# A change to a kernel

A Trainium2 kernel in raw Bass. Each change is traced through the code before it is run; then its result is given, and at the end why.

## The inputs

From the reference program:

~~~python
kernel_name = 'mk_cond_seq_d2_seqx_r8_4e81e3'
~~~

The reference program's inputs, by name, type and shape:

~~~text
x: float32 [2, 512, 144]
cond_1152: float32 [2, 144]
L0_cond_w_adaln: float32 [144, 864]
L0_cond_b_adaln: float32 [864]
L0_cond_w_qkv: float32 [144, 432]
L0_cond_b_qkv: float32 [432]
L0_cond_w_proj: float32 [144, 144]
L0_cond_b_proj: float32 [144]
L0_cond_w_gate: float32 [144, 4]
L0_cond_w1: float32 [4, 144, 576]
L0_cond_b1: float32 [4, 576]
L0_cond_w2: float32 [4, 576, 144]
L0_cond_b2: float32 [4, 144]
L1_cond_w_qkv: float32 [144, 432]
L1_cond_b_qkv: float32 [432]
L1_cond_w_proj: float32 [144, 144]
L1_cond_b_proj: float32 [144]
L1_cond_w_fc1: float32 [144, 576]
L1_cond_b_fc1: float32 [576]
L1_cond_w_fc2: float32 [576, 144]
L1_cond_b_fc2: float32 [144]
L1_cond_w_ada: float32 [144, 864]
L1_cond_b_ada: float32 [864]
~~~

## The kernel

This version passes the check below. Parts that the changes do not touch are left out, as marked.

~~~python
from contextlib import ExitStack
import concourse.bass as bass
from concourse import mybir
F32 = mybir.dt.float32
BF16 = mybir.dt.bfloat16
I32 = mybir.dt.int32
ALU = mybir.AluOpType
ACT = mybir.ActivationFunctionType
AX = mybir.AxisListType
P = 128
B, N, C = 2, 512, 144
NT = N // P
NH, HD = 16, 9
CR = C - P
E, HID = 4, 4 * C
CH = E * HID // P
E2 = E // 2
CHH = CH // 2
CH1 = -(-HID // P)
QKV = 3 + NT // 2
L = 2
EPS = 1e-6
SCALE = HD ** -0.5
PARTS = 3
PAIRS = PARTS * PARTS * HD
MROW = PAIRS
MPARTS = 2
SROWS = MROW + MPARTS
G = 4
HG = NH // G
UNIT_LEAD = 6
OW = 32
STACK = {0: ((0, 2), (16, 1), (32, 0)), 1: ((49, 1), (65, 0)), 2: ((82, 0),)}
BIAS_ROWS = (48, 81, 98)
ROWS = 99
MASK1, MASK2 = 49, 82
WCOLS = {}
_at = 0
for _name, _n in (("qkv0", 3 * C), ("proj0", C), ("gate", E), ("w1", E * HID),
                  ("qkv1", 3 * C), ("proj1", C), ("fc1", HID)):
    WCOLS[_name] = (_at, _n)
    _at += _n
WN = _at
def schedule():
    s = [("ada", 0, 0), ("ln", 0, 0), ("ada", 0, 1), ("ada", 0, 2), ("turn", 0, 0, "a"), ("ada", 1, 0),
         ("ln", 0, 1), ("qkv", 0, 0, 0, QKV), ("ada", 1, 1), ("ada", 1, 2), ("turn", 0, 1, "a"), ("qkv", 0, 1, 0, QKV)]
    s += [("max", 0, u) for u in range(UNIT_LEAD)]
    for l in range(L):
        n0 = B * l
        after = {(4, 3): [("osplit", l, 0)], (5, 0): [("turn", l, 0, "a")], (5, 2): [("proj", l, 0), ("ln", l, 2)],
                 (7, 0): [("turn", l, 0, "b")]}
        if l == 0:
            after[7, 1] = [("gate", 0)]
        else:
            after[0, 3] = [("turn", l, 1, "a")]
            after[1, 0] = [("qkv", l, 1, 0, 1)]
            after[1, 1] = [("qkv", l, 1, 1, 2)]
            after[1, 2] = [("qkv", l, 1, 2, 3)]
            after[1, 3] = [("qkv", l, 1, 3, QKV)]
        for g in range(B * HG):
            for k in range(NT):
                s += [("slot", n0, g, k)] + after.get((g, k), [])
        s += [("tail", n0, 0), ("tail", n0, 1), ("tail", n0, 2), ("osplit", l, 1)]
        if l == 0:
            s += [("fc1", 0, 0, 0, CHH), ("turn", 0, 1, "a"), ("fc2", 0, 0, 0, 2), ("proj", 0, 1), ("ln", 0, 3),
                  ("fc2", 0, 0, 2, NT), ("fc1", 0, 1, 0, CHH), ("turn", 0, 1, "b"), ("fc2", 0, 1, 0, 2),
                  ("gate", 1), ("fc2", 0, 1, 2, NT)]
            s += [("ln", 1, 0), ("fc1", 1, 0, 0, CHH), ("turn", 1, 0, "a"), ("fc2", 1, 0, 0, 2),
                  ("qkv", 1, 0, 0, QKV), ("fc2", 1, 0, 2, NT), ("fc1", 1, 1, 0, 5), ("max", B, 0),
                  ("fc1", 1, 1, 5, 7), ("max", B, 1), ("fc1", 1, 1, 7, CHH)]
            for j in range(NT):
                s += [("max", B, 2 + j), ("fc2", 1, 1, j, j + 1)]
            s += [("ln", 1, 1)]
        else:
            s += [("mlp1", 0, 0, 0, 1), ("turn", 1, 1, "a"), ("proj", 1, 1), ("ln", 1, 3), ("mlp1", 0, 0, 1, CH1),
                  ("mlp2", 0), ("turn", 1, 1, "b"), ("mlp1", 1, 0, 0, CH1), ("mlp2", 1)]
    return s
SCHED = schedule()
LATE0, LATE1 = 10, 6
PIECES = (((0, G), (G, 2 * G), (2 * G, NH)), tuple((h, h + G) for h in range(0, NH, G)))
PIECES_AT = (((0, 1), (0, 3), (1, 1), (1, 3)), ((2, 0), (2, 1), (2, 3), (3, 1)))
def pieces_after(stage):
    if stage[0] == "qkv" and stage[2] == 0 and stage[4] == QKV:
        return [(B * stage[1], piece) for piece in range(len(PIECES[0]))]
    if stage[0] == "slot" and stage[2:] in PIECES_AT[stage[1] // B]:
        return [(stage[1] + 1, PIECES_AT[stage[1] // B].index(stage[2:]))]
    return []
def unit_of(stage):
    u = stage[2] if stage[0] == "max" else NT * stage[2] + stage[3] + UNIT_LEAD if stage[0] == "slot" else None
    return u if u is not None and u < B * NH else None
def tiles_of(stage):
    return stage[3:5] if stage[0] == "max" and len(stage) > 3 else (0, NT)
def turns_pair(stage):
    if stage[0] not in ("max", "slot") or tiles_of(stage)[1] < NT:
        return None
    u = stage[2] if stage[0] == "max" else NT * stage[2] + stage[3] + UNIT_LEAD
    return (NH * stage[1] + u) // 2 - 1 if u % 2 == 0 and 2 <= u <= B * NH else None
def m_landed(pair):
    return (pair % 4, 16 * (pair // 4 + 1)) if 2 * pair < NH else (pair % 4, 16 * ((pair - NH // 2) // 4 + 1))
def finishes(stage):
    if stage[0] == "slot" and stage[2]:
        return stage[2] - 1, stage[3]
    if stage[0] == "tail":
        return B * HG - 1, stage[2]
    return None, None
def banks_used(stage):
    kind, s, t = stage[0], 0, 0
    if kind == "ada":
        t = B if stage[1:] == (0, 0) else 1
    elif kind == "turn":
        t = 2
    elif kind == "qkv":
        t = stage[4] - stage[3]
    elif kind == "proj":
        s = NT // 2
    elif kind == "gate":
        s = 1
    elif kind in ("fc1", "mlp1"):
        t = stage[4] - stage[3]
    elif kind == "fc2":
        s = E2 * (stage[4] - stage[3])
    elif kind == "mlp2":
        s = NT
    if kind == "slot":
        t += G
    u = unit_of(stage)
    if u is not None:
        s += tiles_of(stage)[1] - tiles_of(stage)[0]
    if turns_pair(stage) is not None:
        t += 1
    if finishes(stage)[1] == 2:
        s += 1
    return s, t
S_AT, T_AT = [0], [0]
# ... lines 135 to 138 left out
WHERE = {}
for _i, _stage in enumerate(SCHED):
    WHERE[_stage] = _i
PAIR_STAGE = [i for i, stage in enumerate(SCHED) if turns_pair(stage) is not None]
def pair_turned(pair):
    return T_AT[PAIR_STAGE[pair] + 1]
def tile_used(i):
    _, l, b, buf = SCHED[i]
    if buf == "b":
        return max(j for j, s in enumerate(SCHED)
                   if j > i and (s[:2] == ("fc1" if l == 0 else "mlp1", b)))
    first = min(j for j, s in enumerate(SCHED) if j > i and s[0] in ("qkv", "proj"))
    return max(j for j, s in enumerate(SCHED) if s[:3] == SCHED[first][:3])
BACK_STAGE = [i for i, stage in enumerate(SCHED) if finishes(stage)[1] == 2]
def turned_back(gn):
    return S_AT[BACK_STAGE[gn] + 1]
def scores_ended(n):
    n0, b = n - n % B, n % B
    return T_AT[WHERE[("slot", n0, HG * (b + 1) - 1, NT - 1)]] + G
def hidden_parts(e):
    lo, parts = (e % E2) * HID, []
    while lo < (e % E2 + 1) * HID:
        hi = min((lo // P + 1) * P, (e % E2 + 1) * HID)
        parts.append((lo // P, lo % P, lo % P + hi - lo))
        lo = hi
    return parts
def added_before(i):
    same = [j for j in range(i) if SCHED[j][0] == "fc2" and SCHED[j][1] == SCHED[i][1] and
            SCHED[j][3] < SCHED[i][4] and SCHED[i][3] < SCHED[j][4]]
    return same[-1] + 1 if same else i
def turned_at(i):
    kind, b = SCHED[i][0], SCHED[i][2 if SCHED[i][0] in ("qkv", "proj") else 1]
    buf = "a" if kind in ("qkv", "proj") else "b"
    return T_AT[max(j for j in range(i) if SCHED[j][0] == "turn" and SCHED[j][2:] == (b, buf)) + 1]
def hidden_made(i, c):
    for j in range(i - 1, -1, -1):
        if SCHED[j][0] in ("fc1", "mlp1") and SCHED[j][3] <= c < SCHED[j][4]:
            return T_AT[j] + c - SCHED[j][3] + 1
def build(nc, t, out):
    ctx = ExitStack()
    with ctx:
        def sb(name, shape, dt=F32):
            return ctx.enter_context(nc.sbuf_tensor(name, shape, dt))
        def sem(name):
            return ctx.enter_context(nc.semaphore(name))
        banks = [ctx.enter_context(nc.psum_tensor(f"bank{i}", [P, 512], F32)) for i in range(8)]
        S_BANKS, T_BANKS, O_BANKS = banks[0:3], banks[3:6], banks[6:8]
        NS, NTB = len(S_BANKS), len(T_BANKS)
        qk_dram = nc.dram_tensor("qk_parts", (B * L, 2, PARTS, HD * NH, N), BF16, kind="Internal").ap()
        mod_dram = nc.dram_tensor("modulation", (L, 3, B, 2, C), F32, kind="Internal").ap()
# ... lines 189 to 193 left out
        before = sb("before", [P, E, E])
        wqkv = [sb(f"wqkv{l}", [P, 3 * C]) for l in range(L)]
# ... lines 196 to 203 left out
        wstk = sb("wstk", [ROWS, WN], BF16)
# ... lines 205 to 214 left out
        mod = [sb(f"mod{l}", [P, B, 6, C]) for l in range(L)]
        x = sb("x", [P, B, NT, C])
        hN = sb("hN", [P, NT, C])
        stN = sb("stN", [P, NT, 100], BF16)
        rest = sb("rest", [P, NT, CR])
        oN = [sb(f"oN{b}", [P, NT, C]) for b in range(B)]
        hT = {"a": [sb("hTa", [P, N])] * B, "b": [sb(f"hTb{b}", [P, N]) for b in range(B)]}
        hS = {"a": [sb("hSa", [ROWS, N], BF16)] * B, "b": [sb(f"hSb{b}", [ROWS, N], BF16) for b in range(B)]}
        Qs = [sb(f"Qs{b}", [P, NH, N], BF16) for b in range(B)]
        Ks = [sb(f"Ks{b}", [P, NH, N], BF16) for b in range(B)]
        Va = [sb(f"Va{b}", [P, NT, NH, OW]) for b in range(B)]
        prob = sb("prob", [P, 2 * G * N])
        probs = prob[:, :].rearrange("p (k g n) -> p k g n", k=2, g=G)
        oT = sb("oT", [P, 2, N])
        nmax = sb("nmax", [P, 2, 2 * NT])
        mpart = sb("mpart", [P, 2, MPARTS, 2 * NT], BF16)
        mT = sb("mT", [MPARTS * 2 * NT, 2, P], BF16)
        rec = sb("rec", [P, NT, G])
        big = sb("big", [P, CHH * N])
        hmid = big[:, :].rearrange("p (c n) -> p c n", n=N)
        wraw = big[0:ROWS, 0:WN]
# ... lines 236 to 259 left out
        ld_c = sem("ld_c")
        ld_ada = [sem(f"ld_ada{l}") for l in range(L)]
        ld_qkv = sem("ld_qkv")
        ld_raw = [sem("ld_raw0"), sem("ld_raw1")]
        ld_w = [sem(f"ld_w{l}") for l in range(L)]
        c_ready = sem("c_ready")
        ones_ready = sem("ones_ready")
        ones_in = sem("ones_in")
        v_ready = [sem(f"v_ready{b}") for b in range(B)]
        s_full, s_free = sem("s_full"), sem("s_free")
        t_full, t_free = sem("t_full"), sem("t_free")
        silu_exp = sem("silu_exp")
        silu_done = sem("silu_done")
# ... lines 273 to 284 left out
        m_in = [sem(f"m_in{i}") for i in range(4)]
# ... lines 286 to 296 left out
        def _(sp):
            def row(v):
                return v.rearrange("(a n) -> a n", a=1)
# ... lines 300 to 328 left out
            for i, stage in enumerate(SCHED):
# ... lines 330 to 341 left out
                for n, piece in pieces_after(stage):
                    b, parts = n % B, qk_dram[n]
                    sp.wait_ge(qk_out[n], 4 * 16)
                    if n >= B:
                        sp.wait_ge(t_full, scores_ended(n - B))
                    lo, hi = PIECES[b][piece]
                    cols, done = slice(lo * N, hi * N), qk_in[n][piece]
                    src = parts[1].rearrange("j (d h) n -> d j (h n)", h=NH)[:, :, cols]
                    for i_ in range(PARTS):
                        r = HD * PARTS * i_
                        sp.dma_start(Ks[b][r:r + HD * PARTS, lo:hi, :], src).then_inc(done, 16)
                    src = parts[0].rearrange("i (d h) n -> (i d) (h n)", h=NH)[:, cols]
                    for j in range(PARTS):
                        sp.dma_start(Qs[b][j:PAIRS:PARTS, lo:hi, :], src).then_inc(done, 16)
                if stage[0] == "ada" and stage[1:] != (0, 0):
                    _, l, part = stage
                    sp.wait_ge(t_free, T_AT[i + 1])
                    sp.dma_start(mod_dram[l, part], mod_row[l, part]).then_inc(mod_out, 16)
                if stage == ("max", 0, UNIT_LEAD - 1):
                    sp.wait_ge(mod_out, 16 * (3 * L - 1))
                if stage[0] == "slot" and late:
                    done, place, source = late.pop(0)
                    sp.dma_start(place, source).then_inc(done, 16)
                pair = turns_pair(stage)
                if pair is not None and 2 * pair < NH:
                    n, h = 2 * pair // NH, 2 * pair % NH
                    sp.wait_ge(t_free, T_AT[i + 1])
                    sp.dma_start(Qs[n % B][MROW:SROWS, h:h + 2, :], mT[:, pair % 2, :]).then_inc(m_in[pair % 4], 16)
        @block.gpsimd
        def _(pool):
            G_ = nc.gpsimd
# ... lines 373 to 394 left out
            def link(ins):
                step[0] += 1
                ins.then_inc(pool_step, 1)
                pool.wait_ge(pool_step, step[0])
            def split_weights(a, n):
                raw, stk = wraw[:, a:a + n], wstk[:, a:a + n]
                link(G_.tensor_copy(stk, raw))
                link(G_.tensor_scalar(stk, stk, mask1[0:ROWS, 0:1], 0.0, ALU.mult, ALU.add))
                link(G_.tensor_tensor(raw, raw, stk, ALU.add))
                link(G_.tensor_copy(stk, raw))
                link(G_.tensor_scalar(stk, stk, mask2[0:ROWS, 0:1], 0.0, ALU.mult, ALU.add))
                return G_.tensor_tensor(stk, raw, stk, ALU.add)
# ... lines 407 to 445 left out
        def _(dve):
            V = nc.vector
            step = [0]
            def signal(ins):
                step[0] += 1
                ins.then_inc(dve_step, 1)
                return step[0]
            def link(ins):
                dve.wait_ge(dve_step, signal(ins))
            def take(at):
                dve.wait_ge(s_full, at + 1)
                return S_BANKS[at % NS]
            turn_stages = [i for i, stage in enumerate(SCHED) if stage[0] == "turn"]
            prepared = [0]
            def natural_free():
                if prepared[0]:
                    dve.wait_ge(t_full, T_AT[turn_stages[prepared[0] - 1] + 1])
                prepared[0] += 1
# ... lines 464 to 481 left out
            def heads_innermost(l):
                a = WCOLS[f"qkv{l}"][0]
                for src, dst in ((wqkv[l][:, :], wqk[l][:, :]), (wstk[:, a:a + 3 * C], wqk_stk[l][:, :])):
                    for w in range(2):
                        ins = V.tensor_copy(dst[:, w * P:(w + 1) * P].rearrange("p (d h) -> p d h", h=NH),
                                      src[:, w * C:(w + 1) * C].rearrange("p (h d) -> p d h", d=HD)[:, 0:HD - 1, :])
                    ins = V.tensor_copy(dst[:, 2 * P:2 * C], src[:, HD - 1:2 * C:HD])
                ins.then_inc(w_ready, 1)
            def norm(bs, l, b, shift, scale, amid=True):
                for c in range(B)[bs]:
                    for k in range(NT):
                        ins = V.bn_stats(stats[:, c, k, :], x[:, c, k, :])
                done = signal(ins)
                yield
                dve.wait_ge(dve_step, done)
                for c in range(B)[bs]:
                    for k in range(NT):
                        ins = V.bn_aggr(mv[:, c, k, :], stats[:, c, k, :])
                done = signal(ins)
                yield
                dve.wait_ge(dve_step, done)
                natural_free()
                def centre(tiles):
                    for k in tiles:
                        ins = V.scalar_tensor_tensor(hN[:, k, :], x[:, b, k, :], mv[:, b, k, 0:1],
                                                     mod[l][:, b, scale, :], ALU.subtract, ALU.mult)
                    return ins
                done = signal(V.tensor_scalar(var[:, bs, :], mv[:, bs, :, 1], EPS, None, ALU.add))
                yield
                dve.wait_ge(dve_step, done)
                r, bits = rs[:, bs, :], rs[:, bs, :].bitcast(I32)
                done = signal(V.tensor_single_scalar(bits, var[:, bs, :].bitcast(I32), 1, ALU.arith_shift_right))
                yield
                dve.wait_ge(dve_step, done)
                done = signal(V.tensor_scalar(bits, bits, -1.0, float(0x5F3759DF), ALU.mult, ALU.add))
                yield
                dve.wait_ge(dve_step, done)
                for newton in range(3):
                    if amid:
                        centre([newton])
                    done = signal(V.tensor_tensor(nw[:, bs, 0, :], r, r, ALU.mult))
                    yield
                    dve.wait_ge(dve_step, done)
                    if amid and newton == 1:
                        centre([3])
                    done = signal(V.scalar_tensor_tensor(nw[:, bs, 1, :], nw[:, bs, 0, :], -0.5, var[:, bs, :],
                                                         ALU.mult, ALU.mult))
                    yield
                    dve.wait_ge(dve_step, done)
                    done = signal(V.scalar_tensor_tensor(r, nw[:, bs, 1, :], 1.5, r, ALU.add, ALU.mult))
                    yield
                    dve.wait_ge(dve_step, done)
                if not amid:
                    dve.wait_ge(t_free, T_AT[WHERE[("ada", 0, 0)] + 1])
                    done = signal(centre(range(NT)))
                    yield
                    dve.wait_ge(dve_step, done)
                yield from norm_end(l, b, shift)
            def norm_end(l, b, shift):
                for k in range(NT):
                    ins = V.scalar_tensor_tensor(hN[:, k, :], hN[:, k, :], rs[:, b, k:k + 1], mod[l][:, b, shift, :],
                                                 ALU.mult, ALU.add)
                done = signal(ins)
                yield
                dve.wait_ge(dve_step, done)
                yield from split_stack(hN[:, :, P:C])
            def norm_again(l, b, shift, scale):
                natural_free()
                for k in range(NT):
                    ins = V.scalar_tensor_tensor(hN[:, k, :], x[:, b, k, :], mv[:, b, k, 0:1], mod[l][:, b, scale, :],
                                                 ALU.subtract, ALU.mult)
                done = signal(ins)
                yield
                dve.wait_ge(dve_step, done)
                yield from norm_end(l, b, shift)
            beside = []
            def advance():
                while beside:
                    if next(beside[0], "ended") != "ended":
                        return
                    beside.pop(0)
            def finish():
                while beside:
                    advance()
            def split_max_first(pair, s_at):
                if pair >= 2:
                    dve.wait_ge(t_full, pair_turned(pair - 2))
                dve.wait_ge(s_free, s_at)
                V.tensor_copy(mpart[:, pair % 2, 0, :], nmax[:, pair % 2, :]).then_inc(m_first, 1)
            def split_max_second(pair):
                dve.wait_ge(m_first, pair + 1)
                V.tensor_tensor(mpart[:, pair % 2, 1, :], nmax[:, pair % 2, :], mpart[:, pair % 2, 0, :],
                                ALU.subtract).then_inc(m_split, 1)
            def gate_rows(l, b, gate, tiles):
                return mod[l][:, b, gate, :].unsqueeze(1).to_broadcast([P, tiles, C])
            def split_chunk(n, c, copied):
                rows = (P, P, 2 * NH)[c]
                f, q = qkf[n][0:rows, c, :], qkp[n]
                dve.wait_ge(t_free, copied)
                done = signal(V.tensor_tensor(f, f, q[0:rows, c, 0, :], ALU.subtract))
                yield
                dve.wait_ge(dve_step, done)
                done = signal(V.tensor_copy(q[0:rows, c, 1, :], f))
                yield
                dve.wait_ge(dve_step, done)
                V.tensor_tensor(q[0:rows, c, 2, :], f, q[0:rows, c, 1, :], ALU.subtract).then_inc(qk_split, 1)
            def add_experts(b):
                done = signal(V.tensor_tensor(y[:, :, :], y[:, :, :], gate_rows(0, b, 5, NT), ALU.mult))
                yield
                dve.wait_ge(dve_step, done)
                done = signal(V.tensor_tensor(x[:, b], x[:, b], y[:, :, :], ALU.add))
                yield
                dve.wait_ge(dve_step, done)
            def add_mlp(b, read):
                dve.wait_ge(s_free, read)
                done = signal(V.tensor_tensor(y[:, :, :], y[:, :, :], gate_rows(1, b, 5, NT), ALU.mult))
                yield
                dve.wait_ge(dve_step, done)
                V.tensor_tensor(x[:, b], x[:, b], y[:, :, :], ALU.add).then_inc(x_ready, 1)
            V.memset(onesb, 1.0).then_inc(ones_ready, 1)
            for r in BIAS_ROWS:
                V.memset(stN[:, :, r:r + 1], 1.0)
            V.memset(ones[:, :], 1.0)
            V.memset(siluBr[:, :, :], 1.0)
            link(V.memset(Va[0][:, :, :, :], 0.0))
            V.memset(Va[0][:, :, :, HD:HD + 1], 1.0).then_inc(v_ready[0], 1)
            for i, stage in enumerate(SCHED):
                kind, s_at = stage[0], S_AT[i]
                if kind == "ada":
                    if stage[1:] == (0, 0):
# ... lines 612 to 637 left out
                elif kind == "turn":
                    finish()
                    if prepared[0] == 1:
                        dve.wait_ge(ld_qkv, 16)
                        dve.wait_ge(w_split, 1)
                        heads_innermost(0)
                elif kind == "qkv":
                    _, l, b, first, last = stage
                    n = B * l + b
                    chunks = [c for c in range(3) if first <= c < last]
                    if n == B * L - 1:
                        for c in chunks:
                            beside.append(split_chunk(n, c, T_AT[i] + c - first + 1))
                        continue
                    finish()
                    chunks = [split_chunk(n, c, T_AT[i] + c + 1) for c in chunks]
                    for part in range(PARTS):
# ... lines 655 to 748 left out
                if u is not None:
                    pair, odd = (NH * stage[1] + u) // 2, u % 2
                    half = pair % 2
                    for k in range(*tiles_of(stage)):
                        bank = take(s_at + k - tiles_of(stage)[0])
                        V.tensor_reduce(nmax[:, half, odd * NT + k:odd * NT + k + 1], bank[:, :], AX.X, ALU.max,
                                        negate=True).then_inc(s_free, 1)
                        if k == 0 and not odd and u:
                            split_max_first(pair - 1, s_at)
                        elif k == 1 and not odd and u:
                            split_max_second(pair - 1)
                        else:
                            advance()
                            if stage[1] and u < B * NH // 2:
                                advance()
                if turns_pair(stage) is not None and u is None:
                    split_max_first(turns_pair(stage), s_at)
                    split_max_second(turns_pair(stage))
                g, k = finishes(stage)
                if k == 1 and kind == "tail":
                    gn = HG * stage[1] + g
                    dve.wait_ge(p_used, NT * (gn + 1))
                    dve.wait_ge(s_full, turned_back(gn - 2))
                    V.tensor_copy(oT[:, gn % 2, :], O_BANKS[gn % 2][:, :]).then_inc(o_copied, 1)
                if k == 2:
                    b, hg = g // HG, g % HG
# ... lines 775 to 778 left out
                    V.tensor_tensor(dst, o[:, :, :, 0:HD], rec[:, :, :].unsqueeze(3).to_broadcast([P, NT, G, HD]),
                                    ALU.mult).then_inc(s_free, 1)
                    dve.wait_ge(s_free, at + 1)
        @block.scalar
        def _(act):
            A = nc.scalar
            last_use = {}
            def take(at):
                act.wait_ge(t_full, at + 1)
                return T_BANKS[at % NTB]
# ... lines 789 to 796 left out
            for i, stage in enumerate(SCHED):
# ... lines 798 to 828 left out
                elif kind == "qkv":
# ... lines 830 to 837 left out
                    if n == B + 1 and first == 0:
                        act.wait_ge(s_full, S_AT[WHERE[("fc2", 1, 1, NT - 1, NT)] + 1])
                    for c in range(first, last):
                        bank = take(t_at + c - first)
                        if c < 3:
                            rows = (P, P, 2 * NH)[c]
                            A.activation(qkf[n][0:rows, c, :], bank[0:rows, :], ACT.Copy)
                            A.activation(qkp[n][0:rows, c, 0, :], bank[0:rows, :], ACT.Copy).then_inc(t_free, 1)
                            continue
                        if c == 3 and n < B:
                            act.wait_ge(v_ready[n], 1)
                        elif c == 3:
                            act.wait_ge(p_used, NT * HG * (n - 1))
                        k = c - 3
                        A.activation(Va[b][:, 2 * k:2 * k + 2, :, 0:HD],
                                     bank[:, 0:2 * C].rearrange("p (t h d) -> p t h d", t=2, d=HD),
                                     ACT.Copy).then_inc(t_free, 1)
                elif kind == "gate":
                    b = stage[1]
                    act.wait_ge(logit_ready, b + 1)
                    if b:
                        act.wait_ge(cw_ready, b)
                    A.activation(gex[:, :, :], lg[:, :, :], ACT.Exp).then_inc(gate_exp, 1)
                elif kind in ("fc1", "mlp1"):
                    lo, hi = stage[3:5]
                    prev = [j for j in range(i) if SCHED[j][0] in ("fc2", "mlp2")]
                    if prev and lo == 0:
                        act.wait_ge(s_full, S_AT[prev[-1] + 1])
                    if stage[:2] == ("mlp1", 0) and lo == 0:
                        act.wait_ge(qk_out[B * L - 1], 4 * 16)
                    if kind == "fc1" and stage[1:] == (0, 0, 0, CHH):
                        act.wait_ge(w_split, 4)
                    for c in range(lo, hi):
                        rows = P if kind == "fc1" else min(P, HID - c * P)
                        bank = take(t_at + c - lo)
                        A.activation(hmid[0:rows, c, :], bank[0:rows, :], ACT.Gelu_apprx_tanh).then_inc(t_free, 1)
                if kind == "slot":
                    _, n0, g, k = stage
                    done = NT * (HG * n0 + g) + k
                    if g == 0 and k == 0:
                        act.wait_ge(qk_out[n0], 4 * 16)
                    for j in range(G):
                        bank = take(t_at + j)
                        if done >= 2 and j == 0:
                            act.wait_ge(p_used, done - 1)
                        A.activation(probs[:, k % 2, j, :], bank[:, :], ACT.Exp, scale=SCALE).then_inc(t_free, 1)
                pair = turns_pair(stage)
                if pair is not None:
                    if pair >= 2:
                        at, count = m_landed(pair - 2)
                        act.wait_ge((m_in if 2 * (pair - 2) < NH else m_pool)[at], count)
                    bank = take(T_AT[i + 1] - 1)
                    A.activation(mT[:, pair % 2, :], bank[0:MPARTS * 2 * NT, 0:P // 2].bitcast(BF16), ACT.Copy)\
                        .then_inc(t_free, 1)
                g, k = finishes(stage)
                if k == 1 and kind == "slot":
                    gn = HG * stage[1] + g
                    act.wait_ge(p_used, NT * (gn + 1))
                    if gn >= 2:
                        act.wait_ge(s_full, turned_back(gn - 2))
                    A.activation(oT[:, gn % 2, :], O_BANKS[gn % 2][:, :], ACT.Copy).then_inc(o_copied, 1)
            for n, (b, tiles) in enumerate(((0, slice(0, NT)), (1, slice(0, NT // 2)), (1, slice(NT // 2, NT)))):
                act.wait_ge(x_ready, n + 1)
                act.dma_start(out[b].rearrange("(t p) c -> p t c", p=P)[:, tiles, :],
                              x[:, b, tiles, :]).then_inc(stored, 16)
            act.wait_ge(stored, 16 * 3)
        @block.tensor
        def _(pe):
            M = nc.tensor
            turns = [0]
            from_attention = set()
            def fill_s(at):
                if at >= NS:
                    pe.wait_ge(s_free, at - NS + 1)
                return S_BANKS[at % NS]
            def fill_t(at):
                if at >= NTB:
                    pe.wait_ge(t_free, at - NTB + 1)
                return T_BANKS[at % NTB]
            def stacked(name, lo, hi):
                a, _ = WCOLS[name]
                return wstk[:, a + lo:a + hi]
            def second(n0, g, k):
                gn = HG * n0 + g
                b, h0 = g // HG, G * (g % HG)
                if k == 0 and gn >= 2:
                    pe.wait_ge(o_copied, gn - 1)
                pe.wait_ge(t_free, T_AT[WHERE[("slot", n0, g, k)]] + G)
                for j in range(G):
                    ins = M.matmul(O_BANKS[gn % 2][OW * j:OW * (j + 1), :], Va[b][:, k, h0 + j, :],
                                   probs[:, k % 2, j, :], start=(k == 0), stop=(k == NT - 1), skip_group_check=True)
                ins.then_inc(p_used, 1)
            for i, stage in enumerate(SCHED):
# ... lines 931 to 961 left out
                elif kind == "qkv":
# ... lines 963 to 966 left out
                    pe.wait_ge(w_ready, 1 + l)
                    pe.wait_ge(*((ld_qkv, 16) if l == 0 else (ld_w[1], 16 * LATE1)))
                    for c, lo, cols in ((0, 0, P), (1, P, P), (2, 2 * P, 2 * NH)):
                        if first <= c < last:
                            bank = fill_t(t_at + c - first)
                            M.matmul(bank[0:cols, :], wqk[l][:, lo:lo + cols], h[:, :], start=True, stop=False)
                            pe.wait_ge(t_free, turned)
                            M.matmul(bank[0:cols, :], wqk_stk[l][:, lo:lo + cols], s[:, :],
                                     start=False, stop=True).then_inc(t_full, 1)
                    for k2 in range(max(first - 3, 0), last - 3):
                        bank = fill_t(t_at + 3 + k2 - first)
                        for k in range(2):
                            at = slice((2 * k2 + k) * P, (2 * k2 + k + 1) * P)
                            M.matmul(bank[:, k * C:(k + 1) * C], h[:, at], wqkv[l][:, 2 * C:3 * C],
                                     start=True, stop=False)
                            ins = M.matmul(bank[:, k * C:(k + 1) * C], s[:, at], stacked(f"qkv{l}", 2 * C, 3 * C),
                                           start=False, stop=True)
                        ins.then_inc(t_full, 1)
                elif kind == "proj":
                    _, l, b = stage
                    h, s = hT["a"][b], hS["a"][b]
                    turned = turned_at(i)
                    pe.wait_ge(t_free, turned - 1)
                    pe.wait_ge(w_split, 2 if l == 0 else 4)
                    pe.wait_ge(ld_w[l], 16 * (LATE1 if l else LATE0))
                    for k2 in range(NT // 2):
                        bank = fill_s(s_at + k2)
                        for k in range(2):
                            at = slice((2 * k2 + k) * P, (2 * k2 + k + 1) * P)
                            M.matmul(bank[:, k * C:(k + 1) * C], h[:, at], wproj[l][:, :], start=True, stop=False)
                            if k2 == 0 and k == 0:
                                pe.wait_ge(t_free, turned)
                            ins = M.matmul(bank[:, k * C:(k + 1) * C], s[:, at], stacked(f"proj{l}", 0, C),
                                           start=False, stop=True)
                        ins.then_inc(s_full, 1)
                elif kind == "gate":
                    b = stage[1]
# ... lines 1004 to 1043 left out
                elif kind == "mlp2":
                    for k in range(NT):
                        bank = fill_s(s_at + k)
                        for c in range(CH1):
                            rows = min(P, HID - c * P)
                            if k == 0:
                                pe.wait_ge(t_free, hidden_made(i, c))
                            ins = M.matmul(bank[:, 0:C], hmid[0:rows, c, k * P:(k + 1) * P], wfc2[0:rows, c, :],
                                           start=(c == 0), stop=(c == CH1 - 1))
                        ins.then_inc(s_full, 1)
                u = unit_of(stage)
                first, last = tiles_of(stage)
                for k4 in range(NT):
                    if u is not None and first <= k4 < last:
                        n, h_ = stage[1] + u // NH, u % NH
                        b = n % B
                        for piece, (lo, _) in enumerate(PIECES[b]):
                            if k4 == 0 and h_ == lo:
                                pe.wait_ge(qk_in[n][piece], 16 * 2 * PARTS)
                        bank = fill_s(s_at + k4 - first)
                        M.matmul(bank[:, :], Qs[b][0:MROW, h_, k4 * P:(k4 + 1) * P], Ks[b][0:MROW, h_, :],
                                 start=True, stop=True).then_inc(s_full, 1)
                    if kind == "slot":
                        _, n0, g, k = stage
                        b, h0 = g // HG, G * (g % HG)
                        if n0 == 0 and g == 0 and k == 0 and k4 == 0:
                            pe.wait_ge(ones_in, 16 * B)
                        if k == 0 and k4 % 2 == 0:
                            pair = (NH * n0 + G * g + k4) // 2
                            at, count = m_landed(pair)
                            pe.wait_ge((m_in if 2 * pair < NH else m_pool)[at], count)
                        bank = fill_t(t_at + k4)
                        M.matmul(bank[:, :], Ks[b][0:SROWS, h0 + k4, k * P:(k + 1) * P], Qs[b][0:SROWS, h0 + k4, :],
                                 start=True, stop=True).then_inc(t_full, 1)
                if kind == "slot" and (g or k):
                    second(n0, *((g, k - 1) if k else (g - 1, NT - 1)))
# ... lines 1080 to 1095 left out
def kernel(**inputs):
# ... lines 1097 to 1102 left out
    for name, value in inputs.items():
        a = _np.ascontiguousarray(value)
        arrays[f"in_{name}_dram"] = a
        args[name] = nc.dram_tensor(f"in_{name}_dram", a.shape, _mybir.dt.from_np(a.dtype),
                                    kind="ExternalInput").ap()
    out = nc.dram_tensor("out_0_dram", (B, N, C), F32, kind="ExternalOutput").ap()
# ... lines 1109 to 1112 left out
~~~

## The check

Each version is built for the chip and then run in the instruction-level simulator with its race detector on. The run must end, and the outputs must be finite and agree with the reference within bounds. A version can fail by a data race, a semaphore race, a deadlock, NaN or inf, wrong values, a read of memory that it has not written, or a refusal by the build. The simulator fills memory that was never written with NaN and refuses most reads of bytes that still belong to an earlier tile. The race detector takes semaphore waits and drains, with what follows from them, as order. Queue order serves between TensorE's matmuls and transposes, except in the row-tile case below; on another engine it does not order a compute instruction's write after an earlier compute instruction's read, whatever the distance. It also counts as data races, when nothing orders them, two engines on one PSUM bank and 32-partition quadrant, reads included; two matmuls from different row tiles of one tiling mode into one bank and quadrant; and two Pool instructions in which different Q7 cores both read or both write the same 16 partitions, the cores being counted from each operand's start partition. A wait on an engine's compute instruction covers its earlier compute instructions. Most reads of SBUF or PSUM bytes last written under another tensor's name are refused, padding included.

## Change 1, to the kernel above

~~~diff
--- before.py
+++ after.py
@@ -43,20 +43,25 @@
 WN = _at
 def schedule():
     s = [("ada", 0, 0), ("ln", 0, 0), ("ada", 0, 1), ("ada", 0, 2), ("turn", 0, 0, "a"), ("ada", 1, 0),
-         ("ln", 0, 1), ("qkv", 0, 0, 0, QKV), ("ada", 1, 1), ("ada", 1, 2), ("turn", 0, 1, "a"), ("qkv", 0, 1, 0, QKV)]
-    s += [("max", 0, u) for u in range(UNIT_LEAD)]
+         ("ln", 0, 1), ("qkv", 0, 0, 0, 3), ("early", 0), ("qkv", 0, 0, 3, QKV), ("emax", 0, 0), ("early", 1),
+         ("emax", 0, 1), ("turn", 0, 1, "a"), ("emax", 0, 2), ("ada", 1, 1), ("emax", 0, 3), ("mturn", 0), ("mturn", 1)]
+    s += [("emax", 1, 0), ("ada", 1, 2)] + [("emax", 1, k) for k in range(1, NT)]
     for l in range(L):
         n0 = B * l
         after = {(4, 3): [("osplit", l, 0)], (5, 0): [("turn", l, 0, "a")], (5, 2): [("proj", l, 0), ("ln", l, 2)],
                  (7, 0): [("turn", l, 0, "b")]}
         if l == 0:
             after[7, 1] = [("gate", 0)]
+            after[0, 0] = [("qkv", l, 1, 0, 1)]
+            after[0, 1] = [("qkv", l, 1, 1, 2)]
+            after[0, 2] = [("qkv", l, 1, 2, 3)]
+            after[0, 3] = [("qkv", l, 1, 3, QKV)]
         else:
-            after[0, 3] = [("turn", l, 1, "a")]
-            after[1, 0] = [("qkv", l, 1, 0, 1)]
-            after[1, 1] = [("qkv", l, 1, 1, 2)]
-            after[1, 2] = [("qkv", l, 1, 2, 3)]
-            after[1, 3] = [("qkv", l, 1, 3, QKV)]
+            after[0, 2] = [("turn", l, 1, "a")]
+            after[0, 3] = [("qkv", l, 1, 0, 1)]
+            after[1, 0] = [("qkv", l, 1, 1, 2)]
+            after[1, 1] = [("qkv", l, 1, 2, 3)]
+            after[1, 2] = [("qkv", l, 1, 3, QKV)]
         for g in range(B * HG):
             for k in range(NT):
                 s += [("slot", n0, g, k)] + after.get((g, k), [])
@@ -65,8 +70,8 @@
             s += [("fc1", 0, 0, 0, CHH), ("turn", 0, 1, "a"), ("fc2", 0, 0, 0, 2), ("proj", 0, 1), ("ln", 0, 3),
                   ("fc2", 0, 0, 2, NT), ("fc1", 0, 1, 0, CHH), ("turn", 0, 1, "b"), ("fc2", 0, 1, 0, 2),
                   ("gate", 1), ("fc2", 0, 1, 2, NT)]
-            s += [("ln", 1, 0), ("fc1", 1, 0, 0, CHH), ("turn", 1, 0, "a"), ("fc2", 1, 0, 0, 2),
-                  ("qkv", 1, 0, 0, QKV), ("fc2", 1, 0, 2, NT), ("fc1", 1, 1, 0, 5), ("max", B, 0),
+            s += [("ln", 1, 0), ("fc1", 1, 0, 0, CHH - 1), ("turn", 1, 0, "a"), ("fc1", 1, 0, CHH - 1, CHH),
+                  ("qkv", 1, 0, 0, QKV), ("fc2", 1, 0, 0, NT), ("fc1", 1, 1, 0, 5), ("max", B, 0),
                   ("fc1", 1, 1, 5, 7), ("max", B, 1), ("fc1", 1, 1, 7, CHH)]
             for j in range(NT):
                 s += [("max", B, 2 + j), ("fc2", 1, 1, j, j + 1)]
@@ -78,9 +83,10 @@
 SCHED = schedule()
 LATE0, LATE1 = 10, 6
 PIECES = (((0, G), (G, 2 * G), (2 * G, NH)), tuple((h, h + G) for h in range(0, NH, G)))
-PIECES_AT = (((0, 1), (0, 3), (1, 1), (1, 3)), ((2, 0), (2, 1), (2, 3), (3, 1)))
+PIECES_AT = (((1, 1), (1, 3), (2, 1), (2, 3)), ((1, 3), (2, 0), (2, 2), (3, 0)))
+EARLY = 6
 def pieces_after(stage):
-    if stage[0] == "qkv" and stage[2] == 0 and stage[4] == QKV:
+    if stage[0] == "qkv" and stage[2] == 0 and stage[3] == 0:
         return [(B * stage[1], piece) for piece in range(len(PIECES[0]))]
     if stage[0] == "slot" and stage[2:] in PIECES_AT[stage[1] // B]:
         return [(stage[1] + 1, PIECES_AT[stage[1] // B].index(stage[2:]))]
@@ -91,6 +97,8 @@
 def tiles_of(stage):
     return stage[3:5] if stage[0] == "max" and len(stage) > 3 else (0, NT)
 def turns_pair(stage):
+    if stage[0] == "mturn":
+        return stage[1]
     if stage[0] not in ("max", "slot") or tiles_of(stage)[1] < NT:
         return None
     u = stage[2] if stage[0] == "max" else NT * stage[2] + stage[3] + UNIT_LEAD
@@ -103,6 +111,8 @@
     if stage[0] == "tail":
         return B * HG - 1, stage[2]
     return None, None
+def early_heads(group):
+    return range(G * group, min(G * (group + 1), EARLY))
 def banks_used(stage):
     kind, s, t = stage[0], 0, 0
     if kind == "ada":
@@ -111,6 +121,10 @@
         t = 2
     elif kind == "qkv":
         t = stage[4] - stage[3]
+    elif kind == "early":
+        t = 2
+    elif kind == "emax":
+        s = len(early_heads(stage[1]))
     elif kind == "proj":
         s = NT // 2
     elif kind == "gate":
@@ -218,7 +232,8 @@
         stN = sb("stN", [P, NT, 100], BF16)
         rest = sb("rest", [P, NT, CR])
         oN = [sb(f"oN{b}", [P, NT, C]) for b in range(B)]
-        hT = {"a": [sb("hTa", [P, N])] * B, "b": [sb(f"hTb{b}", [P, N]) for b in range(B)]}
+        hTb = sb("hTb", [P, B, N])
+        hT = {"a": [sb("hTa", [P, N])] * B, "b": [hTb[:, b, :] for b in range(B)]}
         hS = {"a": [sb("hSa", [ROWS, N], BF16)] * B, "b": [sb(f"hSb{b}", [ROWS, N], BF16) for b in range(B)]}
         Qs = [sb(f"Qs{b}", [P, NH, N], BF16) for b in range(B)]
         Ks = [sb(f"Ks{b}", [P, NH, N], BF16) for b in range(B)]
@@ -226,6 +241,10 @@
         prob = sb("prob", [P, 2 * G * N])
         probs = prob[:, :].rearrange("p (k g n) -> p k g n", k=2, g=G)
         oT = sb("oT", [P, 2, N])
+        wearly = sb("wearly", [P, 2, 2, P])
+        wearly_stk = Qs[1][:, :, :].rearrange("p h n -> p (h n)")[0:ROWS, NH * N - 4 * P:NH * N]\
+            .rearrange("p (s w c) -> p s w c", s=2, w=2)
+        qk_early = (oT, hTb)
         nmax = sb("nmax", [P, 2, 2 * NT])
         mpart = sb("mpart", [P, 2, MPARTS, 2 * NT], BF16)
         mT = sb("mT", [MPARTS * 2 * NT, 2, P], BF16)
@@ -263,6 +282,7 @@
         ld_raw = [sem("ld_raw0"), sem("ld_raw1")]
         ld_w = [sem(f"ld_w{l}") for l in range(L)]
         c_ready = sem("c_ready")
+        early_ready = sem("early_ready")
         ones_ready = sem("ones_ready")
         ones_in = sem("ones_in")
         v_ready = [sem(f"v_ready{b}") for b in range(B)]
@@ -357,13 +377,13 @@
                     _, l, part = stage
                     sp.wait_ge(t_free, T_AT[i + 1])
                     sp.dma_start(mod_dram[l, part], mod_row[l, part]).then_inc(mod_out, 16)
-                if stage == ("max", 0, UNIT_LEAD - 1):
+                if stage == ("emax", 1, NT - 1):
                     sp.wait_ge(mod_out, 16 * (3 * L - 1))
                 if stage[0] == "slot" and late:
                     done, place, source = late.pop(0)
                     sp.dma_start(place, source).then_inc(done, 16)
                 pair = turns_pair(stage)
-                if pair is not None and 2 * pair < NH:
+                if pair is not None and 2 * pair < NH and stage[0] != "mturn":
                     n, h = 2 * pair // NH, 2 * pair % NH
                     sp.wait_ge(t_free, T_AT[i + 1])
                     sp.dma_start(Qs[n % B][MROW:SROWS, h:h + 2, :], mT[:, pair % 2, :]).then_inc(m_in[pair % 4], 16)
@@ -487,6 +507,14 @@
                                       src[:, w * C:(w + 1) * C].rearrange("p (h d) -> p d h", d=HD)[:, 0:HD - 1, :])
                     ins = V.tensor_copy(dst[:, 2 * P:2 * C], src[:, HD - 1:2 * C:HD])
                 ins.then_inc(w_ready, 1)
+            def heads_early():
+                a = WCOLS["qkv0"][0]
+                for src, dst in ((wqkv[0][:, :], wearly), (wstk[:, a:a + 3 * C], wearly_stk)):
+                    for w in range(2):
+                        ins = V.tensor_copy(dst[:, :, w, :].rearrange("p s (j r) -> p s j r", j=G)[:, :, :, 0:HD],
+                                            src[:, w * C:w * C + 2 * G * HD]
+                                            .rearrange("p (s j d) -> p s j d", j=G, d=HD))
+                ins.then_inc(early_ready, 1)
             def norm(bs, l, b, shift, scale, amid=True):
                 for c in range(B)[bs]:
                     for k in range(NT):
@@ -602,6 +630,8 @@
             for r in BIAS_ROWS:
                 V.memset(stN[:, :, r:r + 1], 1.0)
             V.memset(ones[:, :], 1.0)
+            V.memset(wearly[:, :, :, :], 0.0)
+            V.memset(wearly_stk[:, :, :, :], 0.0)
             V.memset(siluBr[:, :, :], 1.0)
             link(V.memset(Va[0][:, :, :, :], 0.0))
             V.memset(Va[0][:, :, :, HD:HD + 1], 1.0).then_inc(v_ready[0], 1)
@@ -641,11 +671,18 @@
                         dve.wait_ge(ld_qkv, 16)
                         dve.wait_ge(w_split, 1)
                         heads_innermost(0)
+                        heads_early()
+                elif kind == "emax":
+                    _, group, k = stage
+                    for h in early_heads(group):
+                        bank = take(s_at + h - G * group)
+                        V.tensor_reduce(nmax[:, h // 2 % 2, h % 2 * NT + k:h % 2 * NT + k + 1], bank[:, :], AX.X,
+                                        ALU.max, negate=True).then_inc(s_free, 1)
                 elif kind == "qkv":
                     _, l, b, first, last = stage
                     n = B * l + b
                     chunks = [c for c in range(3) if first <= c < last]
-                    if n == B * L - 1:
+                    if b:
                         for c in chunks:
                             beside.append(split_chunk(n, c, T_AT[i] + c - first + 1))
                         continue
@@ -759,7 +796,8 @@
                             split_max_second(pair - 1)
                         else:
                             advance()
-                            if stage[1] and u < B * NH // 2:
+                            if u < B * NH // 2:
+                                advance()
                                 advance()
                 if turns_pair(stage) is not None and u is None:
                     split_max_first(turns_pair(stage), s_at)
@@ -852,6 +890,10 @@
                         A.activation(Va[b][:, 2 * k:2 * k + 2, :, 0:HD],
                                      bank[:, 0:2 * C].rearrange("p (t h d) -> p t h d", t=2, d=HD),
                                      ACT.Copy).then_inc(t_free, 1)
+                elif kind == "early":
+                    for w in range(2):
+                        bank = take(t_at + w)
+                        A.activation(qk_early[stage[1]][:, w, :], bank[:, :], ACT.Copy).then_inc(t_free, 1)
                 elif kind == "gate":
                     b = stage[1]
                     act.wait_ge(logit_ready, b + 1)
@@ -889,6 +931,10 @@
                     bank = take(T_AT[i + 1] - 1)
                     A.activation(mT[:, pair % 2, :], bank[0:MPARTS * 2 * NT, 0:P // 2].bitcast(BF16), ACT.Copy)\
                         .then_inc(t_free, 1)
+                    if kind == "mturn":
+                        act.wait_ge(t_free, T_AT[i + 1])
+                        act.dma_start(Qs[0][MROW:SROWS, 2 * pair:2 * pair + 2, :], mT[:, pair % 2, :])\
+                            .then_inc(m_in[pair % 4], 16)
                 g, k = finishes(stage)
                 if k == 1 and kind == "slot":
                     gn = HG * stage[1] + g
@@ -982,6 +1028,23 @@
                             ins = M.matmul(bank[:, k * C:(k + 1) * C], s[:, at], stacked(f"qkv{l}", 2 * C, 3 * C),
                                            start=False, stop=True)
                         ins.then_inc(t_full, 1)
+                elif kind == "early":
+                    pe.wait_ge(early_ready, 1)
+                    pe.wait_ge(t_free, turned_at(WHERE[("qkv", 0, 0, 0, 3)]))
+                    for w in range(2):
+                        bank = fill_t(t_at + w)
+                        M.matmul(bank[:, :], wearly[:, stage[1], w, :], hT["a"][0][:, :], start=True, stop=False)
+                        M.matmul(bank[:, :], wearly_stk[:, stage[1], w, :], hS["a"][0][:, :], start=False, stop=True)\
+                            .then_inc(t_full, 1)
+                elif kind == "emax":
+                    _, group, k = stage
+                    pe.wait_ge(t_free, T_AT[WHERE[("early", group)] + 1])
+                    qk = qk_early[group]
+                    for h in early_heads(group):
+                        j = h - G * group
+                        rows = slice(P // G * j, P // G * j + HD)
+                        M.matmul(fill_s(s_at + j)[:, :], qk[rows, 0, k * P:(k + 1) * P], qk[rows, 1, :],
+                                 start=True, stop=True).then_inc(s_full, 1)
                 elif kind == "proj":
                     _, l, b = stage
                     h, s = hT["a"][b], hS["a"][b]
@@ -1058,7 +1121,7 @@
                         n, h_ = stage[1] + u // NH, u % NH
                         b = n % B
                         for piece, (lo, _) in enumerate(PIECES[b]):
-                            if k4 == 0 and h_ == lo:
+                            if k4 == 0 and (h_ == lo or n == 0 and h_ == EARLY and lo < EARLY):
                                 pe.wait_ge(qk_in[n][piece], 16 * 2 * PARTS)
                         bank = fill_s(s_at + k4 - first)
                         M.matmul(bank[:, :], Qs[b][0:MROW, h_, k4 * P:(k4 + 1) * P], Ks[b][0:MROW, h_, :],
~~~

### Trace

**Step 1. Diff inventory.**
- `schedule`: qkv(0,0) becomes (0,3) and (3,QKV); adds `early`, `emax`, `mturn`; qkv(0,1) is cut into four stages after slots (0,0)..(0,3). Layer 1 moves one slot earlier; the fc1/fc2 around turn(1,0,"a") are regrouped.
- `PIECES_AT`, `EARLY`, `pieces_after`, `turns_pair`, `early_heads`, `banks_used`: indices and bank counts.
- `hTb` becomes one tensor. `wearly` (2048 bytes per partition) is new; `wearly_stk` is the last 512 bf16 columns of `Qs[1]`; `qk_early = (oT, hTb)`. Semaphore `early_ready` is new.
- SP: the `mod_out` wait moves; `mturn` pairs leave SP.
- DVE: `heads_early`, two memsets, emax reductions, `if b:` deferred splitting, more `advance`.
- ACT: early copies and the mturn DMA. PE: early, emax and the `qk_in` condition.

**Step 2. Counts.** emax(0,k) uses 4 S banks and emax(1,k) uses 2, so mturn 0 has `s_at` = 16 and slot(0,0) has 16+8 = 24. early uses T = 2 and mturn T = 1. Pairs: mturn gives 0 and 1; slot(0,0) has u = 6, giving pair 2. The last layer-0 slot gives u = 37 and None; u = 32 gives 15; max(B,2) gives 16. `PAIR_STAGE[pair]` stays dense.

**Step 3. Weight layout.** Source `w*C : w*C+72` splits into s=2, j=4, d=9, so head = 4s+j, matching the "(h d)" order in `heads_innermost`. Destination columns are 32j..32j+8, the rest zero. Is memset before copy ordered on DVE? `link(V.memset(Va[0]...))` follows both memsets and waits on a later DVE instruction, covering them. The copies wait for `ld_qkv` and `w_split`; PE waits for `early_ready`, which closes the reads.

**Step 4. `wearly_stk` inside `Qs[1]`.** It spans columns 7680..8191 of the flattened tensor, all 99 rows written by memset. The later writer of rows 0..80 is the SP piece for heads 12..15, after `sp.wait_ge(qk_out[n], 4 * 16)`. That follows the qkv(0,1) copies, whose `t_full` comes after PE's early matmuls. The name is the same throughout. The placement of `qkf`/`qkp` is left out and is not guessed at.

**Step 5. Overwrite of hTa.** `tile_used` for turn(0,0,"a") names qkv(0,0,3,QKV), while early(1) reads hTa afterwards. Can turn(0,1,"a") overwrite it? ACT runs `take(t_at + w)` for early(1) before that turn, and `t_full` covers both PE matmuls. If ACT makes the turn's copies, as the printed DVE branch suggests, this orders them. For b=1, `tile_used` finds the last stage starting ("qkv",0,1), hence slot (0,3)'s follower.

**Step 6. oT and hTb.** ACT writes oT in early(0); PE waits `t_free` through early's end and reads in emax(0,0..3). ACT's next oT write, slot(1,1), waits `p_used` at 4, set by PE after those reads. hTb is reused at turn "b" in slot group 7, after many `take`s of later PE work. Both transitions are ordered.

**Step 7. emax row tiles.** Both operands start at 32j, K=9, legal positions 0/32/64/96 by the Trainium skill's TensorE page. Do different row tiles meet in one bank? With three banks, j=3 reuses j=0's bank; `fill_s(3)` waits `s_free` 1, DVE's read after `s_full`. Neighbouring tiles go to different banks. The following K=81 matmul into each bank also waits `s_free`.

**Step 8. nmax.** emax(0) fills halves 0 and 1; emax(1,0) overwrites half 0. Its last reader is `split_max_second(0)`. Program order on DVE is not enough, but `split_max_second(1)` waits `m_first` 2, incremented by the instruction after that reader, so it is covered. Half 1 is overwritten at u=6. Its reader `split_max_second(1)` precedes emax(1) reductions; PE's later fills wait for their `s_free`, then DVE takes `s_full`. Closed transitively. RAW for pair 0 closes on `s_free` 16; pair 2 on 24.

**Step 9. m rows.** ACT's DMA waits `t_free` at `T_AT[i+1]`, its own copy. It writes rows 81..82; SP's pieces write 0..80, so they are disjoint. mT half 0 is reused at pair 2 after `m_in[0]` reaches 16. Could pair 4's increments satisfy a wait for pair 0? Pair 4 is issued after ACT passed pair 2, which required pair 0 landed. Unique.

**Step 10. qk_in.** At u=6 with n=0, los 0 and 4 are both below 6, so PE waits for pieces 0 and 1. This S matmul precedes the first T score matmul at k4=0, hence heads 0..3 are landed too. Head 8 waits for piece 2. For n=1, unit 16 is slot(2,2), with its piece at (1,1); unit 28 is (5,2), with its piece at (2,3).

**Step 11. Deferred chunks and hang.** Chunk 0 is appended after slot(0,0). Slot(0,1), u=7, gives 4×3 = 12 advances; three finish a chunk. Chunk 1 finishes in (0,2), where the even unit gives six; chunk 2 in (0,3). SP waits at (1,1) for `qk_out[1]`; PE needs pair 5, from (1,2), only at (2,0), so no cycle shows. Layer 1's chunk 2 arrives after (1,1); (1,2) gives six advances and (1,3) twelve. The issuers of `qk_out` are left out.

**Step 12. qkv(0,0,3,QKV).** DVE gets an empty `chunks`; its tail is left out. PE runs k2 = 0,1 into `t_at` and `t_at+1`; ACT takes c=3,4 at the same numbers. The earlier stage already waited for `turned`.

**Step 13. Regrouping around turn(1,0,"a").** fc1(1,0,8,9) has lo≠0, but its lo=0 stage already waited for the previous fc2. `hidden_made` locates c=8 in the split stage. fc2(1,0,0,4) uses 8 S banks through the ring. `mod_out` 80 is awaited after all five ada stores are issued in SP's order.

**Step 14. Space.** Growth is 2048 bytes; the total cannot be formed from the printed lines.

**Step 15. Forecast.** No certain fault was found. The riskiest new access is emax(1)'s overwrite of `nmax` half 0, closed by `dve.wait_ge(m_first, pair + 1)` for pair 1; next is hTa under early(1), closed by ACT's `take`. Residual risk lies in left-out alias and DVE qkv lines. The version is expected to pass.

Verdict before the run: it passes the check (chance of passing: 77 in 100).

### Result

The version passed the check.

## Why change 1 passed

A near version failed with a data race:

~~~text
RaceCondition: Single-core race (core 0)
READ(Ks0) without proper synchronization with prior op WRITE(Ks0) that updates qk_in0_1 to 16, but this READ only waited on qk_in0_1 >= 0. The prior op is SDMA packets on HWDGE queue of SP (qSPDynamicHW) engines 0,1,2,3,4,5,6,7,8 (#22 on engine 0).
Prior Instruction I-83 :  SP DMACopy wait:S[qk_out0]>=64 out=[dt.bfloat16@Ks0_set+2048:[[8192, 27], [1, 1], [1, 2048]]] in=[dt.bfloat16@qk_parts_set+223232:[[8192, 9], [73728, 3], [1, 2048]]] queue=qSPDynamicHW mode=Copy oob_is_err=True cce_op=AluOpType.bypass single_packet=False ant_dge_precooked=False  update:S[qk_in0_1]+=16
[cut]
~~~

From that version to this one:

~~~diff
--- before.py
+++ after.py
@@ -1122,5 +1122,5 @@
                         b = n % B
                         for piece, (lo, _) in enumerate(PIECES[b]):
-                            if k4 == 0 and h_ == lo:
+                            if k4 == 0 and (h_ == lo or n == 0 and h_ == EARLY and lo < EARLY):
                                 pe.wait_ge(qk_in[n][piece], 16 * 2 * PARTS)
                         bank = fill_s(s_at + k4 - first)
~~~

The easiest place to break was the first use of the reloaded `Qs[0]`/`Ks[0]`. The old kernel ran `max` units 0 to 5, so `h_ == lo` fired at heads 0 and 4 and PE waited for pieces 0 and 1. Now `emax` takes the maxima of those six heads from `oT` and `hTb`, and the first unit reading `Ks[0]` is u = 6 in slot (0,0). Head 6 equals no `lo` (0, 4, 8).

The clause `n == 0 and h_ == EARLY and lo < EARLY` restores both waits there: each asks for 16 * 2 * 3 = 96. Piece 2 is still awaited at head 8. The slot's score matmuls on heads 0 to 3 come later in PE's stream, so they are covered too.

The near version has only `h_ == lo`. Its message names a READ of `Ks0` that waited on `qk_in0_1 >= 0`, against SP's I-83, which writes from column 2048 = 4 * 512, that is heads 4 to 7 of piece 1. The reader's id is cut; likely it is the head-6 matmul, the first to touch that piece. The deciding rule, from the message and the DMA page: a reader of DMA-written bytes that no other wait or drain orders after the DMA needs the completion semaphore at its full count.

On a chip. No chip run of this version is shown, and a pass in the simulator leaves that open.

The trace in hindsight. The forecast was right. Step 10 decided it: at u = 6 both `lo` values 0 and 4 are below 6, the condition that the near version lacks, and it also noted that the later score matmuls are covered. The trace ranked `nmax` and hTa as riskiest instead, and treated this wait briefly. Step 5 rested on ACT making the turn's copies, steps 4 and 11 on unseen `qkf`/`qkp` placement and `qk_out` issuers, step 12 on an unseen DVE tail, and step 14 could form no total; the pass settles these for the simulator and build only.

To carry over. When a change removes the first loop trips that consumed a DMA-loaded buffer, check that waits keyed to those trips' indices (`h_ == lo`) still fire before the new first reader, for every piece it and its followers touch.
